# A change to a kernel

A Trainium2 kernel in raw Bass. Each change is traced through the code before it is run; then its result is given, and at the end why.

## The inputs

From the reference program:

~~~python
kernel_name = 'mk_decoder_preln_d1_seqx_r4_a7e439'
~~~

The reference program's inputs, by name, type and shape:

~~~text
x: float32 [4, 512, 512]
itok_BxS_13_99985: int32 [4, 512]
ctx_2048: float32 [4, 512, 512]
L0_attn_Wqk: float32 [512, 512]
L0_attn_bqk: float32 [512]
L0_attn_Wv: float32 [512, 512]
L0_attn_bv: float32 [512]
L0_attn_Wu: float32 [512, 512]
L0_attn_bu: float32 [512]
L0_attn_Wo: float32 [512, 512]
L0_attn_bo: float32 [512]
L0_attn_ln_g: float32 [512]
L0_attn_ln_b: float32 [512]
L0_ffn_W_up: float32 [2048, 512]
L0_ffn_W_gate: float32 [2048, 512]
L0_ffn_W_down: float32 [512, 2048]
~~~

## The kernel

This version passes the check below. Parts that the changes do not touch are left out, as marked.

~~~python
from contextlib import ExitStack
import numpy as np
import concourse.bass as bass
from concourse import mybir
ALU = mybir.AluOpType
ACT = mybir.ActivationFunctionType
AX = mybir.AxisListType
F32 = mybir.dt.float32
F16 = mybir.dt.float16
BF16 = mybir.dt.bfloat16
I32 = mybir.dt.int32
P = 128
B, S, D = 4, 512, 512
FF = 2048
K = D // P
T = S // P
NT = B * T
# ... lines 18 to 20 left out
STEPS = NT + E - 1
C = FF // P
# ... lines 23 to 26 left out
PARTS = ((0, 0), (1, 0), (0, 1))
READ = (0, 1, 2, 3, 5, 6, 7)
def decoder(nc, x, itok, ctx_w, Wqk, bqk, Wv, bv, Wu, bu, Wo, bo, ln_g, ln_b, W_up, W_gate, W_down, out):
# ... lines 30 to 37 left out
    att_v = [w.rearrange("(k p) n -> p k n", p=P) for w in (Wqk, Wv, Wu, Wo)]
# ... lines 39 to 43 left out
    x1_dram = nc.dram_tensor("sorted_residual", (NT * P, D + 3), F32, kind="Internal").ap()
    x1_v = x1_dram.rearrange("(c p) d -> p c d", p=P)
    rows = sb("rows", [P, NT, D + 3])
    w_att = sb("w_att", [P, 4, 2, K, D], F16)
# ... lines 48 to 50 left out
    nrm = sb("nrm", [P, T, D])
# ... lines 52 to 72 left out
    tok = sb("tok", [P, NT], I32)
    tokf = sb("tokf", [P, NT])
    last = sb("last", [P, E])
    base = sb("base", [P, E])
    pos_f = sb("pos_f", [P, NT])
    pos = sb("pos", [P, NT], I32)
# ... lines 79 to 88 left out
    xT = late[:, 0].bitcast(F16).rearrange("p (i k s) -> p i k s", i=2, k=K)
    a32 = late[:, 1, 0:2 * D].rearrange("p (i d) -> p i d", i=2)
    kvm = late[:, 1, 2 * D:3 * D].rearrange("p (k e) -> p k e", k=K)
    head_mask = late[:, 1, 3 * D:4 * D].rearrange("p (k e) -> p k e", k=K)
    rt = region[:, 5, 0, 0:(3 * E + 1 + E) * NT].rearrange("p (e c) -> p e c", c=NT)
    ge, member, before = rt[:, 0:E + 1], rt[:, E + 1:2 * E + 1], rt[:, 2 * E + 1:3 * E + 1]
    scan = region[:, 5, 1, 0:2 * E * NT].rearrange("p (i e c) -> p i e c", i=2, e=E)
    qT, kk, vv, uT, on = [region[:, i] for i in range(5)]
# ... lines 97 to 100 left out
    sorted_T = w_att[:].rearrange("p a b c d -> p (a b c d)")
    x3T = w_att
    att_slot = [stage[:, 0], stage[:, 1], on, n2[:, :, :]]
    out_slot = [w_moe[:, 0].rearrange("p a b c -> p (a b c)").bitcast(F32).rearrange("p (t d) -> p t d", t=T)[:, t] for t in range(T)]
    unit_slot = [stage[:, 0], stage[:, 1], nrm[:, :, :]]
    xs_slot = [n2[:, i] for i in range(3)]
    sv = w_moe[:, E - 1, 0, 0].bitcast(F32)[:, 0:9 * STEPS].rearrange("p (i j) -> p i j", j=STEPS)
    x_half = n2[:].rearrange("p t d -> p (t d)").bitcast(F16).rearrange("p (h n) -> p h n", h=2)
    x_turned = xT.rearrange("p i k (t s) -> p i (k t) s", s=P)
    half_out = x_half.rearrange("p h (k t s) -> p h t k s", k=K, t=T)
    nrm_blocks = nrm[:].rearrange("p t (k s) -> p t k s", s=P)
# ... lines 112 to 114 left out
    H = S // 2
    x3_flat = nrm[:].rearrange("p a d -> p (a d)")
    x3_part = x3_flat.rearrange("p (n s) -> p n s", s=H)
    x3h = stage[:, 1].rearrange("p a d -> p (a d)").bitcast(F16)[:, 0:2 * 7 * H].rearrange("p (h n) -> p h n", h=2)
    x3S = [w_att[:, 2 * i:2 * i + 2].rearrange("p a b c d -> p (a b c d)")[:, 0:2 * 7 * 2 * H] for i in range(2)]
# ... lines 120 to 122 left out
    sums_stage = stage[:, 0].rearrange("p a d -> p (a d)").bitcast(BF16).rearrange("p (j c n) -> p j c n", j=2, c=C // 2)
    top, bottom = slice(0, C // 2), slice(C // 2, C)
    A11, A12, A21, A22 = [[tern[j][:, c, k] for j in range(2)] for c in (top, bottom) for k in (slice(0, D // 2), slice(D // 2, D))]
    S1, S2, S3, S4 = [sums_late[:, 0, j] for j in range(2)], [sums_late[:, 1, j] for j in range(2)], A21, [sums_stage[:, j] for j in range(2)]
    u11, u21, u12, u22 = [n2[:, i] for i in range(4)]
    g11, g21, g12, g22 = tmp[:, 0], tmp[:, 1], tmpA[:, 0], tmpA[:, 1]
# ... lines 129 to 134 stand in the diff
        att_in3 stage_in0 stage_in1 scattered xs_in0 xs_in1 xs_in2 unit_in0 unit_in1 unit_in2
        out_done0 out_done1 out_done2 out_done3
# ... lines 137 to 143 stand in the diff
        x3_stat x3_aggr x3_norm x3_sum x3_hi x3_lo x3_hi_in x3_lo_in up_sums gate_sums
        up_mm up_copy up_add up_act gate_mm gate_copy gate_add hid_mul hid_hi hid_lo down_mm out_made""".split()
    s = {n: sem(n) for n in names}
    def wait_apart(eng, name, value):
        if not isinstance(value, int):
            eng.lower_val(value)
        eng.wait_ge(s["started"], 1)
        eng.wait_ge(s[name], value)
    block = es.enter_context(nc.Block())
    @block.sync
    def _(sp):
# ... lines 155 to 164 stand in the diff
        sp.dma_start(resid[:, T:NT], x_v[:, T:NT]).then_inc(s["x_rest"], 16)
        def expert_weights(b):
            sp.dma_start(stage[:, 0], ctx_v[:, bass.ds(b, 1)].rearrange("p a r d -> p (a r) d")).then_inc(
                s["stage_in0"], 16)
# ... lines 169 to 174 stand in the diff
                expert_weights(b)
                sp.wait_ge(s["w_lo"], 2)
                summed_unit(b, 0, 1)
            else:
                sp.wait_ge(s["abs_done"], 3 * b - 1)
                expert_weights(b)
                sp.wait_ge(s["abs_done"], 3 * b)
# ... lines 182 to 198 stand in the diff
                s[f"unit_in{j}"], 16)
        def sorted_tile(i):
            sp.dma_start(rows[:, i], x1_v[:, i]).then_inc(s[f"xs_in{i % 3}"], 16)
        sp.wait_ge(s["abs_done"], 3 * B - 1)
        unit(0, 0)
        sp.wait_ge(s["abs_done"], 3 * B)
# ... lines 205 to 221 stand in the diff
            for h in range(2):
                sp.wait_ge(s["x3_lo" if h else "x3_hi"], 2 * b + p + 1)
                sp.dma_start_transpose(out=x3S_in[b % 2][:, h, :, p * P:(p + 1) * P], in_=x3h[:, h]).then_inc(
                    s["x3_lo_in" if h else "x3_hi_in"], 16)
        sp.wait_ge(s["z_mm"], 11)
        for b in range(B):
            if b == 1:
                sp.wait_ge(s["z_mm"], STEPS)
            elif b > 1:
                sp.wait_ge(s["gate_mm"], 7 * T * (b - 1))
            for p in range(2):
                x3_turned(b, p)
        for t in range(T):
            sp.wait_ge(s[f"out_done{t}"], 16 * B)
    @block.gpsimd
    def _(pool):
# ... lines 238 to 245 left out
        def late_constants():
            pool.memset(head_mask[:, :, :], 1.0).then_inc(s["pool_const"], 1)
            pool.wait_ge(s["pool_const"], 4)
            hm = head_mask[:].rearrange("p k (j e) -> p k j e", e=HD)
# ... lines 250 to 257 left out
            pool.iota(row_id.rearrange("p n o -> p (n o)"), pattern=[[P, NT]], base=0, channel_multiplier=1).then_inc(s["starts_made"], 1)
        def rsqrt(i, aggr, wait, tiles, done, k):
            wait_apart(pool, aggr, wait)
            pool.tensor_scalar(ve[i][:, tiles], mv[i][:, tiles, 1], LN_EPS, 0.0, ALU.add, ALU.add).then_inc(s[done], 1)
            pool.wait_ge(s[done], 2 * k + 1)
            pool.tensor_tensor(rs[i][:, tiles], ve[i][:, tiles], halfs[:, tiles], ALU.pow).then_inc(s[done], 1)
        def rsqrt_tile(i, aggr, n0, t, done):
            rsqrt(i, aggr, n0 + t + 1, slice(t, t + 1), done, t)
# ... lines 266 to 277 left out
        def batch(b):
            pool.wait_ge(s["x_norm"], T * b + T)
# ... lines 280 to 282 left out
            if b < B - 1:
                rsqrt(0, "x_aggr", T * b + 2 * T, slice(0, T), "rs1", b)
# ... lines 285 to 289 left out
            if b < B - 1:
                rsqrt(1, "o_aggr", T * b + T, slice(0, T), "rs_o", b)
# ... lines 292 to 298 left out
        def step_tables():
# ... lines 300 to 305 left out
            for e in range(1, E):
                made_by(pool.tensor_scalar(last[:, e:e + 1], base[:, e:e + 1], float(NT * P - 1), float(P * e - P + 1),
                                           ALU.min, ALU.add))
            def count_of(dst, src, bounds):
                for n, bound in enumerate(bounds):
                    made_by(pool.tensor_scalar(part[n], src, bound, 0.0, ALU.is_ge, ALU.add))
                made_by(pool.tensor_tensor(dst, part[0], part[1], ALU.add))
                made_by(pool.tensor_tensor(dst, dst, part[2], ALU.add))
            count_of(expert, at, [last[:, e:e + 1] for e in range(1, E)])
            made_by(pool.tensor_scalar(tile, expert, -float(P), 0.0, ALU.mult, ALU.add))
# ... lines 316 to 318 left out
            made_by(pool.tensor_tensor(own[:, :], of_row, expert, ALU.subtract))
            made_by(pool.tensor_scalar(own[:, :], own[:, :], 0.0, CTX_SCALE ** -2, ALU.is_equal, ALU.mult))
            count_of(t4, tile, [float(S * m) for m in range(1, B)])
            made_by(pool.tensor_scalar(t4, t4, float(2 * K * S - S), 0.0, ALU.mult, ALU.add))
            made_by(pool.tensor_tensor(t4, t4, tile, ALU.add))
            made_by(pool.tensor_scalar(row, tile, 1.0 / P, 0.0, ALU.mult, ALU.add))
# ... lines 325 to 327 left out
        for t in range(T):
            rsqrt_tile(0, "x_aggr", 0, t, "rs1_first")
# ... lines 330 to 342 left out
        def third_rsqrt(k):
            rsqrt(0, "x3_aggr", 2 * k + 2, slice(2 * (k % 2), 2 * (k % 2) + 2), "rs3", k)
        def x3_lo(k):
# ... lines 346 to 348 left out
            pool.tensor_tensor(x3h[:, 1], x3_flat[:, 0:7 * H], x3h[:, 0], ALU.subtract).then_inc(s["x3_lo"], 1)
# ... lines 350 to 354 left out
        def hid_lo(n, q, u, g):
            pool.wait_ge(s["hid_hi"], 4 * n + q + 1)
            pool.tensor_tensor(hid[:, u, 1].rearrange("p q s -> p (q s)"), g, hid[:, u, 0].rearrange("p q s -> p (q s)"),
                               ALU.subtract).then_inc(s["hid_lo"], 1)
# ... lines 359 to 363 left out
        def group(b, t):
            n = T * b + t
            if n < NT - 1:
# ... lines 367 to 370 left out
            if n < NT - 1:
# ... lines 372 to 377 left out
        for b in range(B):
            for t in range(T):
                group(b, t)
        send_out(B - 1)
    @block.scalar
    def _(act):
# ... lines 384 to 390 stand in the diff
            if first:
                act.wait_ge(s["w_lo"], 4)
            else:
                act.wait_ge(s["half_hi_in"], 16 * (b1 - 1))
            act.activation(half_out[:, 0], nrm_blocks, ACT.Copy).then_inc(s["half_hi"], 1)
        def split(m):
            act.wait_ge(s[f"att_in{m}"], 16)
            act.activation(w_att[:, m, 0], att_slot[m], ACT.Copy).then_inc(s["w_hi"], 1)
# ... lines 399 to 402 left out
        def affine(b, k):
# ... lines 404 to 406 left out
            act.activation(tmpA[:, k % 2], tr[k % 2][:, :], ACT.Identity, bias=cols[:, 3, k:k + 1],
# ... lines 408 to 411 left out
        def v_act(b, t):
            act.wait_ge(s["v_bias"], T * b + t + 1)
            act.activation(vv[:, t], vv[:, t], ACT.Silu).then_inc(s["v_act"], 1)
# ... lines 415 to 419 left out
        def batch(b, first, last):
            for m in range(K):
                act.wait_ge(s["q_mm"], K * b + m + 1)
                if not first or m >= 2:
                    act.wait_ge(s["q_elu"], K * b + m - 1)
                act.activation(tmp[:, m % 2], acc[m % 2][:, :], ACT.Exp, bias=cols[:, 0, m:m + 1]).then_inc(s["q_exp"], 1)
            if first:
                split(2)
                for t in range(T):
                    v_act(b, t)
            else:
# ... lines 431 to 437 left out
                gated_hi(b - 1, 1)
                v_act(b, 0)
                affine(b - 1, 3)
                gated_hi(b - 1, 2)
                v_act(b, 1)
                gated_hi(b - 1, 3)
# ... lines 444 to 450 stand in the diff
                if not first and t == 1:
                    ctx_hi(b, 2)
            if first:
                ctx_hi(b, 0)
            if last:
                return
            magnitudes(b, 0)
            act.wait_ge(s["a_mul"], K * b)
            for m in range(K):
                u_act(b, m)
                if first and m < 3:
                    ctx_hi(b, m + 1)
                elif not first and m == 0:
                    ctx_hi(b, 3)
                if m == (2 if first else 0):
                    half_hi(b + 1, first)
                if first and m == 0:
                    split(3)
                elif not first and m == 2:
# ... lines 470 to 474 left out
        def u_act(b, m):
            act.wait_ge(s["u_mm"], K * b + m + 1)
            act.activation(uT[:, m], acc[m % 2][:, :], ACT.Silu, bias=cols[:, 1, m:m + 1]).then_inc(s["u_act"], 1)
# ... lines 478 to 481 left out
                act.activation(on[:, t], o_ps[t % 2][:, :], ACT.Copy).then_inc(s["o_copy"], 1)
        def unit_copies(g, j):
            for r in range(T):
                act.wait_ge(s["unit_mm"], T * (3 * g + j) + r + 1)
                if j < 2:
                    dst, src = tern[j][:, bass.ds(T * g + r, 1)].rearrange("p a n -> p (a n)"), q_ps[r][:, :]
# ... lines 488 to 496 stand in the diff
        with act.Fori(1, B - 1) as b:
            batch(b, False, False)
        batch(B - 1, False, True)
        ctx_hi(B - 1, 3)
        magnitudes(B - 1, 0)
        act.wait_ge(s["a_mul"], K * (B - 1))
        o_copies(B - 1)
        magnitudes(B - 1, 1)
        u_act(B - 1, 0)
        magnitudes(B - 1, 2)
        u_act(B - 1, 1)
        u_act(B - 1, 2)
# ... lines 509 to 512 left out
        u_act(B - 1, 3)
# ... lines 514 to 517 left out
        unit_copies(0, 0)
        unit_copies(0, 1)
        def xs_hi(i):
            act.wait_ge(s["tx_mm"], i + 1)
# ... lines 522 to 524 left out
            act.wait_ge(s["x3_sum"], 4 * k + 4)
            if k > 0:
                act.wait_ge(s["x3_hi_in"], 16 * k)
            act.activation(x3h[:, 0], x3_flat[:, 0:7 * H], ACT.Copy).then_inc(s["x3_hi"], 1)
        def expert_step(i):
            act.wait_ge(s["z_mm"], i + 1)
            act.wait_ge(s["h_mul"], i)
# ... lines 532 to 539 stand in the diff
            if i in (12, 15):
                x3_hi((i - 12) // 3)
        xs_hi(0)
        unit_copies(0, 2)
        for i in range(STEPS):
            expert_step(i)
        def silu(n, q, dst, src):
            act.activation(dst, src, ACT.Silu, scale=qs[:, 0:1]).then_inc(s["up_act"], 1)
# ... lines 548 to 578 left out
        hid_hi(NT - 1, 3, 2, g12)
    @block.vector
    def _(dve):
# ... lines 582 to 586 left out
        def normalise(i, dst, src, t, done):
            dve.tensor_scalar(dst, src, mv[i][:, t, 0:1], rs[i][:, t:t + 1], ALU.subtract, ALU.mult).then_inc(s[done], 1)
        def x_tile(n):
            return resid[:, bass.ds(n, 1)].rearrange("p a d -> p (a d)")
        def first_stats(b1, tiles=range(T)):
            for t in tiles:
                tile_stats(0, t, x_tile(T * b1 + t), "x_stat")
            if tiles[-1] == T - 1:
                for t in range(T):
                    aggregate(0, t, "x_stat", T * b1 + T, "x_aggr")
        def first_norm(b1, first):
            dve.wait_ge(s["rs1"], 2 * b1)
            if first:
                dve.wait_ge(s["t1_mm"], T)
            else:
                dve.wait_ge(s["half_lo"], b1 - 1)
            for t in range(T):
                normalise(0, nrm[:, t], x_tile(T * b1 + t), t, "x_norm")
        def half_lo(b1, first):
            dve.wait_ge(s["half_hi"], b1)
            if not first:
# ... lines 608 to 619 stand in the diff
        step = [0]
        def route(ins):
            step[0] += 1
            ins.then_inc(s["route_step"], 1)
            dve.wait_ge(s["route_step"], step[0])
        def routing_members():
            dve.wait_ge(s["tok_in"], 16)
# ... lines 627 to 633 left out
            route(dve.tensor_tensor(member[:, :, :], ge[:, 0:E], ge[:, 1:E + 1], ALU.subtract))
        def routing_starts():
            dve.wait_ge(s["route_mm"], 2)
            route(dve.tensor_copy(scan[:, 0], kv_ps[:, 0:E * NT].rearrange("p (e c) -> p e c", e=E)))
            dve.tensor_tensor(before[:, :, :], kv_ps[:, E * NT:2 * E * NT].rearrange("p (e c) -> p e c", e=E),
                              scan[:, 0], ALU.subtract).then_inc(s["route_read"], 1)
            dve.wait_ge(s["route_read"], 1)
            a, d = 0, 1
            while d < NT:
                dve.tensor_copy(scan[:, 1 - a, :, 0:d], scan[:, a, :, 0:d]).then_inc(s["route_step"], 1)
                step[0] += 1
                route(dve.tensor_tensor(scan[:, 1 - a, :, d:NT], scan[:, a, :, d:NT], scan[:, a, :, 0:NT - d], ALU.add))
                a, d = 1 - a, 2 * d
            count = scan[:, a, :, NT - 1]
# ... lines 648 to 650 left out
            assert d == NT and a == 0
        def routing_positions():
# ... lines 653 to 658 left out
            route(dve.tensor_tensor(before[:, :, :], ge[:, 0:E], member[:, :, :], ALU.mult))
            route(dve.tensor_reduce(pos_f[:, :], before[:, :, :].rearrange("p e c -> p c e"), AX.X, ALU.add))
            dve.tensor_copy(pos[:, :], pos_f[:, :]).then_inc(s["route_pos"], 1)
        def first_tile(t):
            wait_apart(dve, f"x_first{t}", 16)
            tile_stats(0, t, x_tile(t), "x_stat")
            aggregate(0, t, "x_stat", t + 1, "x_aggr")
        def first_tile_norm(t):
            dve.wait_ge(s["rs1_first"], 2 * t + 2)
            normalise(0, nrm[:, t], x_tile(t), t, "x_norm")
        first_tile(0)
# ... lines 670 to 680 stand in the diff
            if k == 0:
                dve.wait_ge(s["route_pos"], 1)
            if last:
                dve.wait_ge(s["u_act"], K * b + k + 1)
            elif k == 0:
                dve.wait_ge(s["u_act"], K * b + K)
# ... lines 687 to 689 left out
            dve.tensor_tensor(a32[:, k % 2], tmpA[:, k % 2], uT[:, k], ALU.mult).then_inc(s["a_mul"], 1)
        def gated_lo(b, k):
            dve.wait_ge(s["a_hi"], K * b + k + 1)
            dve.tensor_tensor(aT[:, 1, k], a32[:, k % 2], aT[:, 0, k], ALU.subtract).then_inc(s["a_lo"], 1)
        def v_bias(b, t):
            dve.wait_ge(s["v_mm"], T * b + t + 1)
            dve.tensor_tensor(vv[:, t], acc[t % 2][:, :], bv_bc[:, :], ALU.add).then_inc(s["v_bias"], 1)
# ... lines 697 to 706 left out
        def residual(b, t):
            dve.wait_ge(s["wo_mm"], T * b + t + 1)
            dve.wait_ge(s["bias_added"], T * b + t + 1)
            dve.tensor_tensor(x_tile(T * b + t), acc[t % 2][:, :], x_tile(T * b + t), ALU.add).then_inc(s["x1_done"], 1)
# ... lines 711 to 721 left out
        def ctx_lo(b, k):
# ... lines 723 to 725 left out
            dve.scalar_tensor_tensor(out=lo, in0=prep[:, :], scalar=CTX_SCALE, in1=hi, op0=ALU.mult,
                                     op1=ALU.subtract).then_inc(s["ctx_lo"], 1)
        def q_elu(b, m):
            dve.wait_ge(s["q_exp"], K * b + m + 1)
            dve.tensor_scalar(tmp[:, m % 2], tmp[:, m % 2], 1.0, -1.0, ALU.min, ALU.add).then_inc(s["q_clip"], 1)
            dve.wait_ge(s["q_clip"], K * b + m + 1)
# ... lines 732 to 750 stand in the diff
                for t in range(T):
                    v_bias(b, t)
                routing_starts()
                ctx_lo(b, 0)
                dve.wait_ge(s["x_rest"], 16)
            else:
# ... lines 757 to 775 left out
                if not last:
                    first_norm(b + 1, False)
# ... lines 778 to 781 left out
            if first:
                first_stats(b + 1)
                ctx_lo(b, 1)
                split(3)
                ctx_lo(b, 2)
                first_norm(b + 1, True)
            ctx_lo(b, 3)
            if not last:
                half_lo(b + 1, first)
# ... lines 791 to 805 left out
        def two_signs(j, second):
            if second:
                dve.tensor_scalar(signs[:, j % 2, 1], unit_slot[j], thr[:, 1, j:j + 1], -1.0, ALU.is_lt,
                                  ALU.mult).then_inc(s["sign_b"], 1)
                return
            dve.wait_ge(s[f"unit_in{j}"], 16)
            if j < 2:
                dve.wait_ge(s["o_mm" if j else "u_mm"], NT)
# ... lines 814 to 816 left out
        def negative(i):
            q, g, j = i + 3, 1 + i // 3, i % 3
            dve.wait_ge(s[f"unit_in{j}"], 16 * (g + 1))
            dve.wait_ge(s["unit_mm"], T * (q - 1))
            dve.tensor_scalar(signs[:, q % 2, 0], unit_slot[j], thr[:, 1, j:j + 1], None, ALU.is_lt).then_inc(s["sign_a"], 1)
        def signed(i):
            q, j = i + 3, i % 3
            dve.wait_ge(s["sign_a"], q + 1)
            dve.scalar_tensor_tensor(out=signs[:, q % 2, 1], in0=unit_slot[j], scalar=thr[:, 0, j:j + 1],
                                     in1=signs[:, q % 2, 0], op0=ALU.is_gt, op1=ALU.subtract).then_inc(s["sign_b"], 1)
# ... lines 827 to 845 left out
        dve.tensor_scalar(qs[:, :], prep[:, 0:3], 1.0 / (FF * D), Q_EPS, ALU.mult, ALU.add).then_inc(s["scale_step"], 1)
        dve.wait_ge(s["scale_step"], 2)
        dve.tensor_scalar(thr[:, 0], qs[:, :], 0.5, None, ALU.mult).then_inc(s["scale_step"], 1)
        dve.tensor_scalar(thr[:, 1], qs[:, :], -0.5, None, ALU.mult).then_inc(s["scale_step"], 1)
        dve.tensor_tensor(hk[:, 1:2], qs[:, 0:1], qs[:, 1:2], ALU.mult).then_inc(s["scale_step"], 1)
        dve.wait_ge(s["scale_step"], 5)
        dve.tensor_scalar(hk[:, 1:2], hk[:, 1:2], qs[:, 2:3], HID_SCALE, ALU.mult, ALU.mult).then_inc(s["scale_step"], 1)
        dve.reciprocal(hk[:, 0:1], qs[:, 0:1]).then_inc(s["scale_step"], 1)
        dve.wait_ge(s["scale_step"], 7)
        dve.tensor_scalar(hk[:, 0:1], hk[:, 0:1], 1.0 / HID_SCALE, None, ALU.mult).then_inc(s["scale_step"], 1)
# ... lines 856 to 867 left out
        def xs_norm(i):
            dve.wait_ge(s[f"xs_in{i % 3}"], 16 * (i // 3 + 1))
            if i >= 3:
                dve.wait_ge(s["tx_mm"], i - 2)
            dve.tensor_scalar(xs_slot[i % 3], x_tile(i), row_mean[:, i], row_root[:, i], ALU.subtract, ALU.mult).then_inc(
                s["xs_norm"], 1)
        def xs_lo(i):
            dve.wait_ge(s["xs_hi"], i + 1)
            hi, lo = (x3T[:, i // T, h, :, (i % T) * P:(i % T + 1) * P] for h in range(2))
            dve.tensor_tensor(lo, tx_ps.rearrange("p (k s) -> p k s", k=K), hi, ALU.subtract).then_inc(s["xs_lo"], 1)
        def y_add(i):
            tile = dve.value_load(step_tile[0:1, i:i + 1], min_val=0, max_val=NT - 1)
            dve.wait_ge(s["y_mm"], i + 1)
            dve.wait_ge(s["y_evac"], i)
            dve.scalar_tensor_tensor(out=x_tile(tile), in0=y_ps[:, :], scalar=own[:, i:i + 1], in1=x_tile(tile),
                                     op0=ALU.mult, op1=ALU.add).then_inc(s["y_evac"], 1)
# ... lines 884 to 889 left out
        def x3_normalise(k):
# ... lines 891 to 895 left out
            normalise(0, nrm[:, 0], left, 2 * p, "x3_norm")
            normalise(0, x3_part[:, 7], right[:, 0:H], 2 * p + 1, "x3_norm")
            normalise(0, x3_part[:, 2], right[:, H:S], 2 * p + 1, "x3_norm")
        def x3_sums(k):
            def less(dst, a, b):
                dve.tensor_tensor(x3_part[:, dst], x3_part[:, a], x3_part[:, b], ALU.subtract).then_inc(s["x3_sum"], 1)
# ... lines 902 to 907 left out
            less(6, 1, 5)
        def weight_sum(j, n):
            done = "gate_sums" if j else "up_sums"
            dst, a, b, op = ((S1, A21, A22, ALU.add), (S3, A11, A21, ALU.subtract), (S2, S1, A11, ALU.subtract),
                             (S4, A12, S2, ALU.subtract))[n]
            if n > 0:
# ... lines 914 to 921 stand in the diff
            if i + 1 < NT:
                xs_lo(i + 1)
            if i + 2 < NT:
                xs_norm(i + 2)
            if i > 0:
                y_add(i - 1)
            if i in (11, 14):
# ... lines 929 to 936 stand in the diff
                dve.wait_ge(s["y_evac"], i)
                x3_stats(i - 9)
            if i == 11:
                dve.wait_ge(s["unit_copy"], 12 * T)
                weight_sum(0, 0)
                weight_sum(1, 0)
# ... lines 943 to 947 left out
                weight_sum(1, 2)
            if i == 16:
                x3_stats(2)
            if i == 17:
                weight_sum(0, 3)
                weight_sum(1, 3)
# ... lines 954 to 960 stand in the diff
            for t, part in zip(tiles, parts):
                dve.wait_ge(s["down_mm"], part)
                if b > 0:
                    dve.wait_ge(s[f"out_done{t}"], 16 * b)
                dve.scalar_tensor_tensor(out=out_slot[t], in0=ffy_ps[t][:, :], scalar=hk[:, 1:2],
                                         in1=x_tile(T * b + t), op0=ALU.mult, op1=ALU.add).then_inc(s["out_made"], 1)
        def gated(n, q, u, g):
            dve.wait_ge(s["up_act"], 4 * n + q + 1)
            dve.scalar_tensor_tensor(out=g, in0=u, scalar=hk[:, 0:1], in1=g, op0=ALU.mult, op1=ALU.mult).then_inc(
                s["hid_mul"], 1)
        def hid_lo(n, q, u, g):
            dve.wait_ge(s["hid_hi"], 4 * n + q + 1)
            dve.tensor_tensor(hid[:, u, 1].rearrange("p q s -> p (q s)"), g, hid[:, u, 0].rearrange("p q s -> p (q s)"),
                              ALU.subtract).then_inc(s["hid_lo"], 1)
        def group(b, t):
            n = T * b + t
            ends = n == NT - 1
# ... lines 978 to 1042 left out
        finish(B - 1, range(T), [4 * NT - 3 + i for i in range(T)])
    @block.tensor
    def _(pe):
        def transposes(dst, src):
            for i in range(4):
                mm = pe.transpose(dst[:, i * P:(i + 1) * P], src(i), ident[:, :])
            return mm
        def partial(dst, lhs, rhs, pairs, chunks, start, stop):
            steps = [(i, j, k) for k in chunks for i, j in pairs]
            for n, step in enumerate(steps):
                mm = pe.matmul(dst, lhs(*step), rhs(*step), start=(start and n == 0), stop=(stop and n == len(steps) - 1))
            return mm
        ones_b = ones[:, :].bitcast(BF16)
        def keep_busy(bank, n):
            for i in range(n):
                pe.matmul(bank[:, 0:P], ones_b[:, 0:P], ones_b[:, P:2 * P], start=True, stop=True)
        def product(dst, lhs, rhs):
            return partial(dst, lhs, rhs, PARTS, range(K), True, True)
# ... lines 1061 to 1069 stand in the diff
        def head_norm(b, last, chunks):
            pe.wait_ge(s["o_norm"], T * b + T)
            for k in chunks:
                if k < 2:
                    pe.wait_ge(s["k_copy"], T * b + 3 + k)
                else:
                    pe.wait_ge(s["n_aff"], K * b + k - 1)
                transposes(tr[k % 2], lambda t: on[:, t, k * P:(k + 1) * P]).then_inc(s["tn_mm"], 1)
        def project(b, bank_free):
            pe.wait_ge(s["w_lo"], 4)
            if bank_free is not None:
                pe.wait_ge(s["a_lo"], K * b + K)
            for t in range(T):
                if t < 2:
                    if bank_free is not None:
                        pe.wait_ge(s["v_bias"], bank_free + t)
                    else:
                        pe.wait_ge(s["u_act"], K * b + 3 + t)
                else:
                    pe.wait_ge(s["x1_done"], T * b + t - 1)
                cut = slice(t * P, (t + 1) * P)
                dst = acc[t % 2][:, :]
                lhs, rhs = lambda i, j, k: aT[:, i, k, cut], lambda i, j, k: w_att[:, 3, j, k]
                if bank_free is None and t == 0:
                    for k in range(K):
                        pe.wait_ge(s["a_lo"], K * b + k + 1)
                        mm = partial(dst, lhs, rhs, PARTS, [k], k == 0, k == K - 1)
                    mm.then_inc(s["wo_mm"], 1)
                else:
                    product(dst, lhs, rhs).then_inc(s["wo_mm"], 1)
        def u_part(b, m, first):
            if m < 2:
                if first:
                    pe.wait_ge(s["v_bias"], 3 + m)
                else:
                    pe.wait_ge(s["x1_done"], T * (b - 1) + 3 + m)
            else:
                pe.wait_ge(s["u_act"], K * b + m - 1)
# ... lines 1108 to 1138 stand in the diff
            if first:
                routing_sums()
            else:
                head_norm(b - 1, False, (0, 1))
            pe.wait_ge(s["w_lo"], 2)
            for t in range(T):
                if t < 2:
# ... lines 1146 to 1148 left out
                cut = slice(t * P, (t + 1) * P)
                product(acc[t % 2][:, :], lambda i, j, k: xT[:, i, k, cut],
                        lambda i, j, k: w_att[:, 1, j, k]).then_inc(s["v_mm"], 1)
# ... lines 1152 to 1156 left out
            for t in range(T):
                if t < 2:
                    if first:
                        pe.wait_ge(s["x_lo"], 3 + t)
# ... lines 1161 to 1164 left out
                transposes(tr[t % 2], lambda k: qT[:, k, t * P:(t + 1) * P]).then_inc(s["tk_mm"], 1)
# ... lines 1166 to 1170 left out
            pe.wait_ge(s["w_lo"], 3)
            if last:
                ctx_part(b, 3)
            else:
                for m in range(K):
                    u_part(b, m, first)
                    if first and m < 3:
                        ctx_part(b, m + 1)
                    elif not first and m == 0:
# ... lines 1180 to 1194 stand in the diff
                        pe.wait_ge(s["o_copy"], T * (b - 1) + 3 + t)
# ... lines 1196 to 1201 stand in the diff
        def routing_sums():
            pe.wait_ge(s["route_step"], E + 3)
            pe.wait_ge(s["pool_const"], 3)
            flat = member[:, :, :].rearrange("p e c -> p (e c)")
            n = E * NT
            pe.matmul(kv_ps[:, 0:n], ones[:, :], flat, start=True, stop=True).then_inc(s["route_mm"], 1)
            pe.matmul(kv_ps[:, n:2 * n], tri[:, :], flat, start=True, stop=True).then_inc(s["route_mm"], 1)
        def unit_transposes(g, j):
            u = 3 * g + j
            pe.wait_ge(s["sign_b"], u + 1)
            for r in range(T):
                if u > 0:
                    pe.wait_ge(s["unit_copy"], T * (u - 1) + r + 1)
                for q in range(T):
                    cut = slice(q * P, (q + 1) * P)
                    for h in range(2) if u < 3 else (1,):
                        mm = pe.matmul(q_ps[r][:, cut], signs[:, u % 2, h, r, cut], ident_b[:, :],
                                       start=(h == 0 or u >= 3), stop=(h == 1))
                mm.then_inc(s["unit_mm"], 1)
        pe.wait_ge(s["pool_const"], 1)
        keep_busy(kv_ps, 46)
        pe.wait_ge(s["ident_made"], 1)
        first_norm()
        keep_busy(kv_ps, 16)
# ... lines 1226 to 1240 left out
        pe.wait_ge(s["o_copy"], NT)
        unit_transposes(0, 0)
        keep_busy(ps[3], 84)
        unit_transposes(0, 1)
        keep_busy(ps[3], 16)
        def xs_transpose(i):
            pe.wait_ge(s["xs_norm"], i + 1)
            pe.wait_ge(s["xs_lo"], i)
            transposes(tx_ps, lambda k: xs_slot[i % 3][:, k * P:(k + 1) * P]).then_inc(s["tx_mm"], 1)
# ... lines 1250 to 1255 left out
        def first(i, e, off):
            w = weights_of(e)
            pe.wait_ge(s["xs_lo"], min(i, NT - 1) + 1)
            pe.wait_ge(s["h_mul"], i)
            product(z_ps[:, :], lambda i, j, k: sorted_T[:, bass.ds(off + (i * K + k) * S, P)], w).then_inc(s["z_mm"], 1)
        def second(i, e):
# ... lines 1262 to 1264 left out
            product(y_ps[:, :], lambda i, j, k: hT[:, i, k * P:(k + 1) * P], w).then_inc(s["y_mm"], 1)
        def expert_step(i, experts, off):
            first(i, experts[i], off)
            if i + 1 < NT:
                xs_transpose(i + 1)
            if i + 1 < STEPS:
                experts.append(expert_of(i + 1))
# ... lines 1272 to 1279 stand in the diff
            return off
        pe.wait_ge(s["route_ready"], 3)
        experts, off = [expert_of(0)], offset_of(0)
        xs_transpose(0)
        unit_transposes(0, 2)
        for i in range(STEPS):
            off = expert_step(i, experts, off)
        def part(bank, w, c, slot, m):
            for q in range(2):
                for h in range(2):
                    for k in range(2):
                        mm = pe.matmul(wk_ps[bank][:, q * H:(q + 1) * H], w[:, c + q, k * P:(k + 1) * P],
                                       x3S_part[slot][:, h, m, k], start=(h == 0 and k == 0), stop=(h == 1 and k == 1))
            return mm
        def down(c, u, tiles, begins, ends):
            for t in tiles:
                for q in range(2):
                    for h in range(2):
                        mm = pe.matmul(ffy_ps[t][:, :], hid[:, u, h, q, (t % 2) * P:(t % 2 + 1) * P], tern[2][:, c + q],
                                       start=(begins and q == 0 and h == 0), stop=(ends and q == 1 and h == 1))
            return mm
        def downs(n, i):
            t, b = n % T, n // T
            u, c, tiles, lo = ((0, 2 * t, (0, 1), 1), (1, C // 2 + 2 * t, (0, 1), 3),
# ... lines 1304 to 1310 left out
            down(c, u, tiles, t == 0 and i % 2 == 0, t == T - 1 and i % 2 == 1).then_inc(s["down_mm"], 1)
        def group(b, t):
            n, slot, c = T * b + t, b % 2, 2 * t
            def up(m, w, x):
                if m == 4:
                    pe.wait_ge(s["up_copy"], n + 1)
                elif m > 4:
                    pe.wait_ge(s["up_add"], 7 * n + READ[m - 4])
                elif n > 0:
                    pe.wait_ge(s["gate_add"], 7 * n - 7 + READ[m + 3])
                part((14 * n + m) % 4, w[0], c, slot, x).then_inc(s["up_mm"], 1)
            def gate(m, w, x):
                if m == 4:
                    pe.wait_ge(s["gate_copy"], n + 1)
                elif m > 4:
# ... lines 1326 to 1347 left out
            if n < NT - 1:
# ... lines 1349 to 1352 left out
            if n == NT - 1:
# ... lines 1354 to 1363 left out
        for t, (first, then) in enumerate((((0, 1), (1, 3)), ((0, 1), (1, 3)), ((3, 3), (2, 4)), ((3, 3), (2, 4)))):
            for u, lo in (first, then):
                pe.wait_ge(s["hid_lo"], 4 * NT - 4 + lo)
                mm = down(c + C // 2 if u in (1, 3) else c, u, (t,), False, u == then[0])
            mm.then_inc(s["down_mm"], 1)
# ... lines 1369 to 1385 left out
~~~

## The check

Each version is built for the chip and then run in the instruction-level simulator with its race detector on. The run must end, and the outputs must be finite and agree with the reference within bounds. A version can fail by a data race, a semaphore race, a deadlock, NaN or inf, wrong values, a read of memory that it has not written, or a refusal by the build. The simulator fills memory that was never written with NaN and refuses most reads of bytes that still belong to an earlier tile.

## Change 1, to the kernel above

~~~diff
--- before.py
+++ after.py
@@ -129,6 +129,7 @@
     hid = w_moe[:, 1].rearrange("p a b c -> p (a b c)").rearrange("p (u h q s) -> p u h q s", u=4, h=2, q=2)
     ps = [es.enter_context(nc.psum_tensor(f"bank{i}", [P, 512], F32)) for i in range(8)]
     acc, tr, kv_ps, o_ps, prep = ps[0:2], ps[2:4], ps[4], ps[5:7], ps[7]
+    first_bank = [ps[2], ps[3], ps[5], ps[6]]
     z_ps, y_ps, tx_ps, th_ps, q_ps = ps[0], ps[1], ps[2], ps[3], ps[4:8]
     ffy_ps, wk_ps = ps[0:4], ps[4:8]
     names = """x_first0 x_first1 x_first2 x_first3 x_rest cols_in rows_in tok_in att_in0 att_in1 att_in2
@@ -137,7 +138,7 @@
         ident_made pool_const started scatter_out starts_made bias_added rs1_first rs1 rs_o rs_o_last rs2 rs2_last rs3
         w_hi w_lo ctx_mm ctx_hi ctx_lo abs_done abs_mm scale_step
         route_step route_pos steps_made route_mm route_read route_ready
-        x_stat x_aggr x_norm t1_mm x_hi x_lo half_hi half_lo half_hi_in half_lo_in
+        x_stat x_aggr x_norm t1_mm x_hi x_hi3 x_lo half_hi half_lo half_hi_in half_lo_in
         q_mm q_exp q_clip q_elu tn_mm n_aff a_mul a_hi a_lo v_mm v_bias v_act wo_mm x1_done
         x2_stat x2_aggr var_eps xs_norm tk_mm k_copy u_mm u_act kv_mm kv_evac o_mm o_copy o_stat o_aggr o_norm
         tx_mm xs_hi xs_lo z_mm z_act h_mul th_mm h_hi h_lo y_mm y_evac sign_a sign_b unit_mm unit_copy
@@ -155,10 +156,14 @@
         for t in range(T):
             sp.dma_start(resid[:, t], x_v[:, t]).then_inc(s[f"x_first{t}"], 16)
         sp.dma_start(att_slot[0], att_v[0]).then_inc(s["att_in0"], 16)
-        for i, v in enumerate((bqk, bu, ln_g, ln_b)):
+        def column_in(i, v):
             sp.dma_start(cols[:, i], column(v), allow_slow_non_contiguous=True).then_inc(s["cols_in"], 16)
+        column_in(0, bqk)
+        sp.dma_start(att_slot[1], att_v[1]).then_inc(s["att_in1"], 16)
         sp.dma_start(tok[:, :], tok_v, allow_slow_non_contiguous=True).then_inc(s["tok_in"], 16)
-        for m in (1, 2, 3):
+        for i, v in ((1, bu), (2, ln_g), (3, ln_b)):
+            column_in(i, v)
+        for m in (2, 3):
             sp.dma_start(att_slot[m], att_v[m]).then_inc(s[f"att_in{m}"], 16)
         sp.dma_start(bv_bc[:, :], bv.partition_broadcast(P)).then_inc(s["rows_in"], 16)
         sp.dma_start(bo_bc[:, :], bo.partition_broadcast(P)).then_inc(s["rows_in"], 16)
@@ -169,6 +174,12 @@
         def summed_unit(b, j, slot):
             sp.dma_start(stage[:, slot], unit_v[j][:, bass.ds(b, 1)].rearrange("p a r d -> p (a r) d")).then_inc(
                 s[f"stage_in{slot}"], 16)
+        def batch_turned(b):
+            sp.wait_ge(s["u_mm"], K * b)
+            sp.wait_ge(s["half_hi"], b)
+            sp.dma_start_transpose(out=x_turned[:, 0], in_=x_half[:, 0]).then_inc(s["half_hi_in"], 16)
+            sp.wait_ge(s["half_lo"], b)
+            sp.dma_start_transpose(out=x_turned[:, 1], in_=x_half[:, 1]).then_inc(s["half_lo_in"], 16)
         def weights(b, first):
             if first:
                 sp.wait_ge(s["w_lo"], 1)
@@ -182,17 +193,14 @@
                 summed_unit(b, 0, 1)
             sp.wait_ge(s["ctx_mm"], 4 * b + 4)
             summed_unit(b, 1, 0)
+            if first:
+                batch_turned(1)
             sp.wait_ge(s["abs_done"], 3 * b + 1)
             summed_unit(b, 2, 1)
-        def batch_turned(b):
-            sp.wait_ge(s["u_mm"], K * b)
-            sp.wait_ge(s["half_hi"], b)
-            sp.dma_start_transpose(out=x_turned[:, 0], in_=x_half[:, 0]).then_inc(s["half_hi_in"], 16)
-            sp.wait_ge(s["half_lo"], b)
-            sp.dma_start_transpose(out=x_turned[:, 1], in_=x_half[:, 1]).then_inc(s["half_lo_in"], 16)
         weights(0, True)
         for b in range(1, B):
-            batch_turned(b)
+            if b > 1:
+                batch_turned(b)
             weights(b, False)
         def unit(g, j):
             sp.dma_start(unit_slot[j], unit_v[j][:, bass.ds(g, 1)].rearrange("p a r d -> p (a r) d")).then_inc(
@@ -205,17 +213,15 @@
         unit(0, 1)
         sp.wait_ge(s["half_lo"], B - 1)
         unit(0, 2)
-        sp.wait_ge(s["sign_b"], 1)
-        unit(1, 0)
         sp.wait_ge(s["scattered"], 16 * NT)
         for i in range(3):
             sorted_tile(i)
-        for n in range(1, 9):
+        for n in range(9):
             sp.wait_ge(s["sign_b"], n + 1)
             unit(1 + n // 3, n % 3)
-            sp.wait_ge(s["tx_mm"], n)
-            sorted_tile(n + 2)
-        for i in range(11, NT):
+            sp.wait_ge(s["tx_mm"], n + 1)
+            sorted_tile(n + 3)
+        for i in range(12, NT):
             sp.wait_ge(s["tx_mm"], i - 2)
             sorted_tile(i)
         def x3_turned(b, p):
@@ -384,7 +390,7 @@
         def first_norm(b1, tiles=range(T)):
             for t in tiles:
                 act.wait_ge(s["t1_mm"], T * b1 + t + 1)
-                act.activation(xT[:, 0, :, t * P:(t + 1) * P], tr[t % 2].rearrange("p (k s) -> p k s", k=K),
+                act.activation(xT[:, 0, :, t * P:(t + 1) * P], first_bank[t].rearrange("p (k s) -> p k s", k=K),
                                ACT.Copy).then_inc(s["x_hi"], 1)
         def half_hi(b1, first):
             act.wait_ge(s["x_norm"], T * b1 + T)
@@ -444,7 +450,7 @@
                 v_act(b, 2)
                 v_act(b, 3)
                 ctx_hi(b, 1)
-            act.wait_ge(s["kv_mm"], b)
+            act.wait_ge(s["kv_mm"], 2 * b)
             for t in range(T):
                 act.wait_ge(s["tk_mm"], T * b + t + 1)
                 act.activation(kk[:, t], tr[t % 2][:, :], ACT.Copy).then_inc(s["k_copy"], 1)
@@ -488,9 +494,8 @@
                 else:
                     dst, src = tern[j][:, T * r:T * r + T, bass.ds(P * g, P)], q_ps[r].rearrange("p (c d) -> p c d", c=T)
                 act.activation(dst, src, ACT.Copy).then_inc(s["unit_copy"], 1)
-        first_norm(0, (0, 1))
+        first_norm(0, (0, 1, 2))
         split(0)
-        first_norm(0, (2, 3))
         split(1)
         act.wait_ge(s["cols_in"], 64)
         batch(0, True, False)
@@ -532,8 +537,8 @@
             act.activation(sil, z_ps[:, :], ACT.Silu, scale=1.0 / CTX_SCALE).then_inc(s["z_act"], 1)
             if i + 1 < NT:
                 xs_hi(i + 1)
-            if i < 9:
-                unit_copies(1 + i // 3, i % 3)
+            if 0 < i < 10:
+                unit_copies(1 + (i - 1) // 3, (i - 1) % 3)
             act.wait_ge(s["th_mm"], i + 1)
             act.wait_ge(s["y_mm"], i)
             act.activation(hT[:, 0], th_ps[:, :], ACT.Copy).then_inc(s["h_hi"], 1)
@@ -608,12 +613,18 @@
                 dve.wait_ge(s["half_lo_in"], 16 * (b1 - 1))
             dve.tensor_tensor(half_out[:, 1], nrm_blocks, half_out[:, 0], ALU.subtract).then_inc(
                 s["half_lo"], 1)
-        def first_norm_lo(b1, tiles):
-            for t in tiles:
-                dve.wait_ge(s["x_hi"], T * b1 + t + 1)
-                cut = slice(t * P, (t + 1) * P)
-                dve.tensor_tensor(xT[:, 1, :, cut], tr[t % 2].rearrange("p (k s) -> p k s", k=K),
-                                  xT[:, 0, :, cut], ALU.subtract).then_inc(s["x_lo"], 1)
+        def first_hi(t):
+            dve.wait_ge(s["t1_mm"], t + 1)
+            dve.tensor_copy(xT[:, 0, :, t * P:(t + 1) * P], first_bank[t].rearrange("p (k s) -> p k s", k=K)).then_inc(
+                s["x_hi3"], 1)
+        def first_lo(t):
+            if t == T - 1:
+                dve.wait_ge(s["x_hi3"], 1)
+            else:
+                dve.wait_ge(s["x_hi"], t + 1)
+            cut = slice(t * P, (t + 1) * P)
+            dve.tensor_tensor(xT[:, 1, :, cut], first_bank[t].rearrange("p (k s) -> p k s", k=K), xT[:, 0, :, cut],
+                              ALU.subtract).then_inc(s["x_lo"], 1)
         def split(m):
             dve.wait_ge(s["w_hi"], m + 1)
             dve.tensor_tensor(w_att[:, m, 1], att_slot[m], w_att[:, m, 0], ALU.subtract).then_inc(s["w_lo"], 1)
@@ -670,11 +681,13 @@
         for t in range(1, T):
             first_tile(t)
             first_tile_norm(t - 1)
-        first_norm_lo(0, (0, 1))
+        first_lo(0)
         first_tile_norm(T - 1)
+        first_lo(1)
+        first_hi(T - 1)
+        first_lo(2)
+        first_lo(3)
         split(0)
-        first_norm_lo(0, (2, 3))
-        split(1)
         routing_members()
         dve.wait_ge(s["cols_in"], 64)
         def gated_mul(b, k, last=False):
@@ -732,19 +745,23 @@
             dve.scalar_tensor_tensor(out=qT[:, m], in0=acc[m % 2][:, :], scalar=cols[:, 0, m:m + 1],
                                      in1=tmp[:, m % 2], op0=ALU.add, op1=ALU.max).then_inc(s["q_elu"], 1)
         def kv_mask(b):
-            dve.wait_ge(s["kv_mm"], b + 1)
             dve.wait_ge(s["pool_const"], 7)
-            dve.tensor_tensor(kvm[:].rearrange("p k e -> p (k e)"), kv_ps[:, :],
-                              head_mask[:].rearrange("p k e -> p (k e)"), ALU.mult).then_inc(s["kv_evac"], 1)
+            for h in range(2):
+                dve.wait_ge(s["kv_mm"], 2 * b + h + 1)
+                cut = slice(2 * h, 2 * h + 2)
+                dve.tensor_tensor(kvm[:, cut], kv_ps.rearrange("p (k e) -> p k e", k=K)[:, cut], head_mask[:, cut],
+                                  ALU.mult).then_inc(s["kv_evac"], 1)
         def batch(b, first, last):
             dve.wait_ge(s["o_mm"], T * b)
             q_elu(b, 0)
             q_elu(b, 1)
-            if not first:
+            if first:
+                split(1)
+            else:
                 head_norm(b - 1)
             q_elu(b, 2)
             q_elu(b, 3)
-            dve.wait_ge(s["kv_mm"], b)
+            dve.wait_ge(s["kv_mm"], 2 * b)
             if first:
                 split(2)
                 dve.wait_ge(s["rows_in"], 32)
@@ -914,8 +931,8 @@
                 dve.wait_ge(s[done], n)
             dve.tensor_tensor(dst[j], a[j], b[j], op).then_inc(s[done], 1)
         def expert_step(i):
-            if i < 9:
-                signed(i)
+            if 0 < i < 10:
+                signed(i - 1)
             dve.wait_ge(s["z_act"], i + 1)
             dve.wait_ge(s["h_hi"], i)
             dve.tensor_tensor(h32, z_ps[:, :], sil, ALU.mult).then_inc(s["h_mul"], 1)
@@ -929,8 +946,8 @@
                 x3_normalise((i - 11) // 3)
             if i in (12, 15):
                 x3_sums((i - 12) // 3)
-            if i + 1 < 9:
-                negative(i + 1)
+            if i < 9:
+                negative(i)
             dve.wait_ge(s["h_hi"], i + 1)
             dve.tensor_tensor(hT[:, 1], th_ps[:, :], hT[:, 0], ALU.subtract).then_inc(s["h_lo"], 1)
             if i in (9, 10):
@@ -954,7 +971,6 @@
         xs_norm(0)
         xs_lo(0)
         xs_norm(1)
-        negative(0)
         for i in range(STEPS):
             expert_step(i)
         def finish(b, tiles, parts):
@@ -1061,9 +1077,7 @@
         def first_norm():
             for t in range(T):
                 pe.wait_ge(s["x_norm"], t + 1)
-                if t >= 2:
-                    pe.wait_ge(s["x_lo"], t - 1)
-                transposes(tr[t % 2], lambda k: nrm[:, t, k * P:(k + 1) * P]).then_inc(s["t1_mm"], 1)
+                transposes(first_bank[t], lambda k: nrm[:, t, k * P:(k + 1) * P]).then_inc(s["t1_mm"], 1)
         def ctx_part(b, k):
             pe.wait_ge(s["ctx_lo"], 4 * b + k)
             transposes(prep, lambda r: stage[:, 0, r, k * P:(k + 1) * P]).then_inc(s["ctx_mm"], 1)
@@ -1108,31 +1122,33 @@
             product(acc[m % 2][:, :], lambda i, j, k: w_att[:, 2, j, k, m * P:(m + 1) * P],
                     lambda i, j, k: xT[:, i, k]).then_inc(s["u_mm"], 1)
         def batch(b, first, last):
-            for m in range(K):
+            def query(m):
+                return (acc[m % 2][:, :], lambda i, j, k: w_att[:, 0, j, k, m * P:(m + 1) * P], lambda i, j, k: xT[:, i, k])
+            if first:
+                pe.wait_ge(s["w_hi"], 1)
+                pe.wait_ge(s["x_hi"], T - 1)
+                pe.wait_ge(s["x_hi3"], 1)
+                for m in range(2):
+                    partial(*query(m), [(0, 0)], range(K), True, False)
+                pe.wait_ge(s["x_lo"], T)
+                for m in range(2):
+                    partial(*query(m), [(1, 0)], range(K), False, False)
+                pe.wait_ge(s["w_lo"], 1)
+                for m in range(2):
+                    partial(*query(m), [(0, 1)], range(K), False, True).then_inc(s["q_mm"], 1)
+                keep_busy(kv_ps, 18)
+            for m in range(2 if first else 0, K):
                 if m < 2:
-                    if not first:
-                        pe.wait_ge(s["u_act"], K * (b - 1) + 3 + m)
+                    pe.wait_ge(s["u_act"], K * (b - 1) + 3 + m)
                 else:
                     pe.wait_ge(s["q_elu"], K * b + m - 1)
-                dst = acc[m % 2][:, :]
-                lhs, rhs = lambda i, j, k: w_att[:, 0, j, k, m * P:(m + 1) * P], lambda i, j, k: xT[:, i, k]
-                if first and m == 0:
-                    pe.wait_ge(s["w_hi"], 1)
-                    pe.wait_ge(s["x_hi"], T)
-                    partial(dst, lhs, rhs, [(0, 0)], range(K), True, False)
-                    pe.wait_ge(s["w_lo"], 1)
-                    partial(dst, lhs, rhs, [(0, 1)], range(K), False, False)
-                    pe.wait_ge(s["x_lo"], T)
-                    partial(dst, lhs, rhs, [(1, 0)], range(K), False, True).then_inc(s["q_mm"], 1)
-                elif m == 0:
+                if m == 0:
                     pe.wait_ge(s["half_hi_in"], 16 * b)
-                    partial(dst, lhs, rhs, [(0, 0), (0, 1)], range(K), True, False)
+                    partial(*query(m), [(0, 0), (0, 1)], range(K), True, False)
                     pe.wait_ge(s["half_lo_in"], 16 * b)
-                    partial(dst, lhs, rhs, [(1, 0)], range(K), False, True).then_inc(s["q_mm"], 1)
+                    partial(*query(m), [(1, 0)], range(K), False, True).then_inc(s["q_mm"], 1)
                 else:
-                    product(dst, lhs, rhs).then_inc(s["q_mm"], 1)
-                if first and m == 1:
-                    keep_busy(kv_ps, 44)
+                    product(*query(m)).then_inc(s["q_mm"], 1)
                 if not first and m == 1:
                     pe.wait_ge(s["stage_in0"], 32 * b + 16)
                     ctx_part(b, 0)
@@ -1180,15 +1196,16 @@
                         ctx_part(b, 3)
             pe.wait_ge(s["k_copy"], T * b + T)
             pe.wait_ge(s["v_act"], T * b + T)
-            pe.wait_ge(s["kv_evac"], b)
+            pe.wait_ge(s["kv_evac"], 2 * b)
             if first:
                 pe.wait_ge(s["route_read"], 1)
             for m in range(K):
                 cut = slice(m * P, (m + 1) * P)
                 for t in range(T):
                     mm = pe.matmul(kv_ps[:, cut], kk[:, t, cut], vv[:, t, cut], start=(t == 0), stop=(t == T - 1))
-            mm.then_inc(s["kv_mm"], 1)
-            pe.wait_ge(s["kv_evac"], b + 1)
+                if m % 2 == 1:
+                    mm.then_inc(s["kv_mm"], 1)
+            pe.wait_ge(s["kv_evac"], 2 * b + 1)
             for t in range(T):
                 if t < 2:
                     if not first:
@@ -1196,6 +1213,8 @@
                 else:
                     pe.wait_ge(s["o_copy"], T * b + t - 1)
                 for k in range(K):
+                    if t == 0 and k == 2:
+                        pe.wait_ge(s["kv_evac"], 2 * b + 2)
                     cut = slice(k * P, (k + 1) * P)
                     mm = pe.matmul(o_ps[t % 2][:, cut], qT[:, k, t * P:(t + 1) * P], kvm[:, k], start=True, stop=True)
                 mm.then_inc(s["o_mm"], 1)
@@ -1272,8 +1291,8 @@
                 off = offset_of(i + 1)
             if i > 0:
                 second(i - 1, experts[i - 1])
-            if i < 9:
-                unit_transposes(1 + i // 3, i % 3)
+            if 0 < i < 10:
+                unit_transposes(1 + (i - 1) // 3, (i - 1) % 3)
             pe.wait_ge(s["h_mul"], i + 1)
             pe.wait_ge(s["h_lo"], i)
             transposes(th_ps, lambda k: h32[:, k * P:(k + 1) * P]).then_inc(s["th_mm"], 1)
~~~

### Trace

1. The hunks in order.
- New `first_bank` = banks 2, 3, 5, 6; new semaphore `x_hi3`.
- SP: the `bqk` column and `att_in1` loads move ahead of `tok`; the other three columns follow.
- SP: `batch_turned(1)` moves inside `weights(0, True)`; the loop calls it only for b > 1.
- SP: the early `unit(1, 0)` goes; the unit loop runs n = 0..8 with `sorted_tile(n + 3)`; the tail starts at 12.
- ACT: `first_norm` reads `first_bank[t]` for tiles 0, 1, 2 only; the `kv_mm` wait becomes 2b; `unit_copies` shifts one step later.
- DVE: new `first_hi`, `first_lo`; `split(1)` moves into `batch`; `kv_mask` splits into two halves of `kv_ps` (bank 4); `kv_mm` wait 2b; `signed`, `negative` shift.
- PE: `first_norm` writes `first_bank[t]` and drops the `x_lo` wait; first-batch queries are interleaved over `acc[0]`, `acc[1]`; `kv_mm` increments twice a batch; `kv_evac` waits become 2b, 2b+1, 2b+2; `unit_transposes` shifts one step.

2. `first_bank`. PE writes banks 2, 3, 5, 6 once each, so no bank is rewritten inside `first_norm` and the dropped `x_lo` wait guarded only that reuse. Do ACT and DVE read one bank together? ACT copies bank 2, 3, 5 after `t1_mm` 1, 2, 3. DVE `first_lo(0..2)` waits `x_hi` 1, 2, 3, so the ACT read of that bank is complete. Bank 6 is read by DVE alone: `first_hi(3)` waits `t1_mm` 4, `first_lo(3)` waits `x_hi3` 1. Later PE writes to banks 2, 3, 5, 6 come after `pe.wait_ge(s["x_lo"], T)` in the first batch, which covers all four `first_lo`. The dropped wait needs no new one in its place.

3. Counts of `x_hi`, `x_lo`. `x_hi` now ends at 3; PE waits `T - 1` = 3 and `x_hi3` 1. `x_lo` still ends at 4, in tile order 0, 1, 2, 3, so the printed wait `x_lo` 3 + t (3, 4) is met. `xT[:, 0]` tile 3 is written by the DVE copy, fp32 PSUM to fp16 SBUF, a legal operand pair.

4. Interleaved queries. `acc[0]` is bank 0 and `acc[1]` is bank 1. Each gets one `start=True` on its first matmul, so neither clears the other's written-bits. In `query(m)` the lambdas close over the parameter m. Pair (1, 0) uses `xT[:, 1]` after `x_lo` 4; pair (0, 1) uses `w_att[:, 0, 1]` after `w_lo` 1. `q_mm` reaches 1 then 2, and m = 2, 3 bring it to 4, as before.

5. Moved `split(1)` on DVE. It sits after `q_elu(0, 1)` and waits `w_hi` 2, which ACT gives before its `batch`. `q_exp` 1, 2 need `q_mm` 1, 2, which need only `w_lo` 1. PE first needs `w_lo` 2 before the v matmuls; PE m = 2 waits `q_elu` 1, given before the split. SP's `w_lo` 2 wait only comes later. The order of `w_lo` stays 0, 1, 2, 3, and no cycle forms.

6. `cols_in`. Still four loads of 16, and both printed waits are for 64, the full count. A part of the other uses of `cols` is left out.

7. Moved `batch_turned(1)`. It waits `u_mm` 4, `half_hi` 1, `half_lo` 1 before `summed_unit(0, 2, 1)`. Does any of those need the third stage load? In ACT's first batch, `half_hi(1)` comes at m = 2, after `magnitudes(b, 0)` only. PE's `u_part` 0..3 and DVE's `half_lo(1, True)` show no wait on that load. The later `magnitudes` calls are left out. The transpose keeps all its own waits, and the printed lines give no cycle.

8. Shifted unit pipeline. Unit u = i + 2 is handled at step i for i = 1..9. DVE `negative(i)` at step i has q = i + 3, waits `unit_mm` 4(i + 2), meaning units up to i + 1, which PE finished at step i − 1. `signed(i - 1)` at step i waits `sign_a` i + 3, given by `negative(i - 1)` in step i − 1. PE step i waits `sign_b` i + 3 and `unit_copy` of unit i + 1, from ACT step i − 1. SP trip n waits `sign_b` n + 1, loads unit n + 3, waits `tx_mm` n + 1, loads tile n + 3. `tx_mm` n + 1 comes from PE step n − 1; tile n + 3 is needed by `xs_norm` at DVE step n + 1; unit n + 3 by `negative(n)` at step n. Trip n = 8 loads unit 11 and tile 11, and the tail starts at 12. Unit (1, 0) now waits behind `scattered`; it is first needed by `negative(0)` at step 0, after `xs_norm(0)`, which already needs the scatter. `unit_copy` 48 at i = 11 is reached at ACT step 9. The chain runs forward on every trip.

9. `kv_mm` and `kv_evac` counts. Batch b raises `kv_mm` to 2b+1 after m = 1 and 2b+2 after m = 3; `kv_evac` likewise. The waits of 2b on ACT, DVE and PE mean the previous batch is done, as b did before. `kvm[:, 0:2]` is read after `kv_evac` 2b+1 and `kvm[:, 2:4]` after 2b+2. The SBUF side is ordered.

10. Bank 4 during the kv matmuls. `kv_ps` is `ps[4]`, one [128, 512] fp32 tensor, 2 KiB per partition: one bank. For b = 0, PE writes columns 0:128 (m = 0) and 128:256 (m = 1), then `mm.then_inc(s["kv_mm"], 1)`. With no wait it issues m = 2, 3: eight matmuls into columns 256:512. DVE h = 0 waits `kv_mm` 1 and reads `kv_ps` k = 0:2, columns 0:256, on all 128 partitions. What orders that read against the m = 2, 3 writes? The next PE wait is `pe.wait_ge(s["kv_evac"], 2 * b + 1)`, placed after the whole m loop. The DVE wait for `kv_mm` 2b+2 guards only h = 1. Nothing lies between them. The columns are disjoint, but the Trainium skill, "PSUM — Partial Sum Buffer", states that a TensorE write and a VectorE read in the same bank and quadrant collide even at different addresses, raising an error and giving the reader wrong data, and that PSUM is to be guarded by bank and quadrant. Both accesses cover all four quadrants of bank 4. Before the change the single read waited for all four m. The body of the call site of `kv_mask` is left out, but the wait that releases the read is printed, and it is met halfway through the writes.

11. Weighing. Steps 2 to 9 close on printed waits, with small parts left out in steps 6 and 7. Step 10 leaves a DVE read and PE writes of bank 4 with no semaphore between them, in every batch and first in batch 0; the missing order holds on every schedule. No earlier deadlock or unwritten read was found. The forecast is a failure by a PSUM bank conflict on `kv_ps`; a pass would need the check to track PSUM by column rather than by bank.

Verdict before the run: it fails with a data race (chance of passing: 17 in 100).

### Result

The version failed with a data race.

~~~text
PsumBankConflict: PSUM bank conflict (core 0): DVE READ(bank4) and the earlier PE WRITE(bank4) both use PSUM bank 4, partitions 0-31, and nothing orders them: the earlier instruction is PE instruction #290 and engine DVE is only synchronized with PE instructions through #282.
Prior Instruction I-4344 :  PE Matmult out=[dt.float32@bank4_set+384:[[512, 128], [1, 128]]] in=[dt.float32@region_set+6016:[[12288, 128], [1, 128]], dt.float32@region_set+3968:[[12288, 128], [1, 128]]] start_tensor_calc=False stop_tensor_calc=True tile_size=(128, 128) tile_position=(0, 0)  update:S[kv_mm]++1
Current Instruction I-1852 : DVE TensorTensor wait:S[kv_mm]>=1 out=[dt.float32@late_set+3072:[[4096, 128], [1, 256]]] in=[dt.float32@bank4_set:[[512, 128], [1, 256]], dt.float32@late_set+3584:[[4096, 128], [1, 256]]] op=AluOpType.mult  update:S[kv_evac]++1
~~~

## Trying a fix

Step 10 found this fault. PE #290 is the last m = 3 matmul, at bank4 +384; DVE holds PE only through #282, eight matmuls earlier. `kv_mask` must wait for both `kv_mm` increments; its two `kv_evac` increments can stay split. No other printed wait releases a half-written bank.

~~~diff
--- before.py
+++ after.py
@@ -748,5 +748,5 @@
             dve.wait_ge(s["pool_const"], 7)
             for h in range(2):
-                dve.wait_ge(s["kv_mm"], 2 * b + h + 1)
+                dve.wait_ge(s["kv_mm"], 2 * b + 2)
                 cut = slice(2 * h, 2 * h + 2)
                 dve.tensor_tensor(kvm[:, cut], kv_ps.rearrange("p (k e) -> p k e", k=K)[:, cut], head_mask[:, cut],
~~~

Both mask reads now follow all sixteen kv matmuls, and the next batch writes bank 4 only after `kv_evac` reaches 2b + 2. PE raises `kv_mm` to 2b + 2 before it waits on `kv_evac`, so no cycle forms. The first two output matmuls may still run before the second half is masked, in another bank. The counts stay unchanged. The remaining risk is a later fault in the shifted unit pipeline or the earlier transpose, partly behind left-out lines. Chance of passing: 86 in 100.

The patched version passed the check.

The run confirms that the `kv_mask` wait was the fault and that nothing later fails in the simulator; the patched version was not run on a chip. The patch cures it, adding only order that one shared bank requires. It gives up the overlap of the first mask half with m = 2, 3, and no printed wait uses the odd `kv_mm` count any more. The split of `kv_evac` stays. No hunk was tested alone.

## Why change 1 failed

`kv_ps` is one PSUM bank, and the Trainium skill, "PSUM — Partial Sum Buffer", states that two engines that access one bank and quadrant at the same time collide even at different columns. Before the change the single `kv_mm` increment followed all four m, and the one read waited for it.

Where the read overlaps the later matmuls on a chip, that page gives a collision error and wrong data for the reader (not run).

The trace in hindsight. Step 10 decided it. Two details outside the cause are off. In step 1 the `bqk` column was already loaded before `tok`: only `att_in1` moves ahead of it, and the other three columns move behind it. In step 7 `summed_unit(0, 2, 1)` is the third summed unit but the fourth load into `stage` within `weights(0, True)`, since `expert_weights` also writes there. Steps 6 and 7 rested partly on left-out lines (a part of the uses of `cols`, the later `magnitudes` calls), and step 10 on the left-out call of `kv_mask`; I-1852 shows that its wait is the printed one. The result settles the doubt of step 11: between two engines the check follows PSUM by bank and partition range, not by column. The patched version keeps the lines of steps 2 to 8 and the counts of step 9, and it passed in the simulator.

To carry over. When a PSUM evacuation is split so that it starts on an earlier increment, check which bank and quadrants the matmuls still to come write. Disjoint columns of one bank do not separate a VectorE read from a TensorE write.
